# A change to a kernel

A Trainium2 kernel in raw Bass. Each change is traced through the code before it is run; then its result is given, and at the end why.

## The inputs

From the reference program:

~~~python
kernel_name = 'mk_prb_d1_jaxref_r4_0c5936'
_drawn_inputs = setup_inputs
def setup_inputs(seed: int=0):
    np.random.seed(seed)
    _w = jnp.asarray
    def _L0_attn_setup():
        import jax, jax.numpy as jnp
        import numpy as np
        HIDDEN = 512
        KEY = 512
        EPS = 1e-05
        key = jax.random.key(seed)
        k1, k2, k3 = jax.random.split(key, 3)
        B, S = (4, 512)
        x = jax.random.normal(k1, (B, S, HIDDEN), dtype=jnp.float32)
        bq = 1.0 / np.sqrt(HIDDEN)
        qkv = jax.random.uniform(k2, (HIDDEN, KEY * 3), minval=-bq, maxval=bq, dtype=jnp.float32)
        bo = 1.0 / np.sqrt(KEY)
        o_proj = jax.random.uniform(k3, (KEY, HIDDEN), minval=-bo, maxval=bo, dtype=jnp.float32)
        gamma = jnp.ones((HIDDEN,), dtype=jnp.float32)
        beta = jnp.zeros((HIDDEN,), dtype=jnp.float32)
        return {'x': x, 'qkv': qkv, 'o_proj': o_proj, 'gamma': gamma, 'beta': beta}
    _L0_attn_in = _L0_attn_setup()
    def _L0_ffn_setup():
        import jax, jax.numpy as jnp
        import numpy as np
        def _sparsify_2to4(h):
            B, S, I = h.shape
            g = h.reshape(B, S, I // 4, 4)
            a = jnp.abs(g)
            _, idx = jax.lax.top_k(a, 2)
            pos = jnp.arange(4)
            mask = (pos == idx[..., 0:1]) | (pos == idx[..., 1:2])
            return (g * mask.astype(g.dtype)).reshape(B, S, I)
        key = jax.random.key(seed)
        k1, k2, k3, k4 = jax.random.split(key, 4)
        B, S, H, I = (4, 512, 512, 2048)
        x = jax.random.normal(k1, (B, S, H), dtype=jnp.float32)
        w_gate = jax.random.normal(k2, (H, I), dtype=jnp.float32) / np.sqrt(H)
        w_up = jax.random.normal(k3, (H, I), dtype=jnp.float32) / np.sqrt(H)
        w_down = jax.random.normal(k4, (I, H), dtype=jnp.float32) / np.sqrt(I)
        return {'x': x, 'w_gate': w_gate, 'w_up': w_up, 'w_down': w_down}
    _L0_ffn_in = _L0_ffn_setup()
    _d = {'L0_attn_x': _L0_attn_in['x'], 'L0_attn_qkv': _L0_attn_in['qkv'], 'L0_attn_o_proj': _L0_attn_in['o_proj'], 'L0_attn_gamma': _L0_attn_in['gamma'], 'L0_attn_beta': _L0_attn_in['beta'], 'L0_ffn_w_gate': _L0_ffn_in['w_gate'], 'L0_ffn_w_up': _L0_ffn_in['w_up'], 'L0_ffn_w_down': _L0_ffn_in['w_down']}
    _x0 = _d['L0_attn_x']
    _d['L0_attn_x'] = jax.random.normal(jax.random.fold_in(jax.random.key(seed), 1), (1, 2048, 512), dtype=_x0.dtype)
    del _x0
    return _d
def setup_inputs(seed=0):
    import zlib
    import numpy as np
    out = dict(_drawn_inputs(seed))
    spreads = {'L0_attn_gamma': (1.0, 0.6), 'L0_attn_beta': (0.0, 0.526)}
    factors = {'L0_attn_qkv': 3.124, 'L0_attn_o_proj': 2.993}
    for name, (base, spread) in spreads.items():
        noise = np.random.default_rng([zlib.crc32(name.encode()), seed]).standard_normal(out[name].shape)
        drawn = base * np.exp(spread * noise) if base else spread * noise
        out[name] = jnp.asarray(drawn.astype(out[name].dtype))
    for name, factor in factors.items():
        out[name] = (out[name] * factor).astype(out[name].dtype)
    return out
~~~

## The kernel

This version passes the check below. Parts that the changes do not touch are left out, as marked.

~~~python
import concourse.bass as bass
from concourse import mybir
from contextlib import ExitStack
ALU = mybir.AluOpType
ACT = mybir.ActivationFunctionType
AX = mybir.AxisListType
F32 = mybir.dt.float32
F32R = mybir.dt.float32r
BF16 = mybir.dt.bfloat16
P = 128
W = 512
EPS = 1e-5
MASKED = -3.0e38
A11, A12, A22, S3, S1, S2, S4 = range(7)
B11, B21, B22, T1, T2, T3, T4 = range(7)
NOP = 7
def attention_ffn(nc, x, x_t, qkv_t, o_proj, gamma, beta, w_units, w_down, out):
    _, S, D = x.shape
    KT = D // P
    NT = S // P
    NCH = S // W
    TC = W // P
    G = 4
    NJ = w_down.shape[0] // (G * P)
    SCALE = float(D) ** -0.5
# ... lines 26 to 33 left out
    row_stats_dram = nc.dram_tensor("row_stats", (NCH, 4, TC, P), F32, kind="Internal").ap()
    xn_dram = nc.dram_tensor("xn_t", (NCH, KT, P, W), F32, kind="Internal").ap()
    resid_dram = nc.dram_tensor("resid", (NT, P, D), F32, kind="Internal").ap()
    NQ = 2 * NJ
    NWU = NQ * 4
    NDU = NJ * 2
    NU = NWU + NDU
    wop_dram = nc.dram_tensor("w_operands", (NWU, P, 2 * NOP * P), F32, kind="Internal").ap()
    dwop_dram = nc.dram_tensor("down_operands", (NJ, 2, P, 2 * 2 * D), F32, kind="Internal").ap()
    def fills(kind, n):
        return [(kind, n, k) for k in range(KT)]
    qk, vo = fills("qk_weight", 0), fills("vo_weight", 0)
    xh, z, v = ([fills(kind, c) for c in range(NCH)] for kind in ("xh", "z", "v"))
    x_stats, x_rstd, x_scale, xh_pre, row_turn, xw_load, row_store, row_spread, xt_load, xn_store = (
        [(kind, c, 0) for c in range(NCH)] for kind in ("x_stats", "x_rstd", "x_scale", "xh_pre", "row_turn", "xw_load", "row_store",
                                                        "row_spread", "xt_load", "xn_store"))
# ... lines 50 to 60 left out
    before = {7: [z[2][0], *z[2][1:4]]}
# ... lines 62 to 90 left out
    def key_tiles(i):
        return [range(g, min(g + TC, i + 1)) for g in range(0, i + 1, TC)]
    RUNS = ((0, 24), (24, NU))
    def passes(step):
        kind, n, _ = step
        if kind in ("qk_weight", "vo_weight", "z", "v"):
            return 12
        if kind in ("scores", "attend"):
            return 3 * (n + 1)
        return 0
    def paced(a, b, run):
        first, last = run
        total, count = sum(passes(step) for step in steps[a:b]), last + 2 - first
        placed, gone, done = [], 0, 0
        for step in steps[a:b]:
            placed.append(step)
            gone += passes(step)
            while done < count and done * total < gone * count:
                placed.append(("unit", first + done, run is RUNS[1]))
                done += 1
        return placed
# ... lines 112 to 114 left out
    HEAD = 2
    turn_no, prod_no, split_no, group_no = {}, {}, {}, {}
    def groups_of(kind, i):
        ng = len(key_tiles(i))
        return range(0, min(HEAD, ng)) if kind == "head" else range(HEAD, ng)
# ... lines 120 to 122 left out
        elif kind in ("head", "attend"):
# ... lines 124 to 129 left out
        elif kind in ("qk_weight", "vo_weight", "z", "v"):
            prod_no[kind, n, k] = len(prod_no)
            split_no[kind, n, k] = len(split_no)
    PROD_RING, TURN_RING, PT_RING, STAGES = 4, 3, 2, 4
    with ExitStack() as ctx:
        def sem(name):
            return ctx.enter_context(nc.semaphore(name))
        KB = 1024
        base = (nc.sbuf_base + 31) // 32 * 32
        def at(name, offset, shape, dt):
            return nc.alloc_sbuf_tensor_at(name, shape, dt, offset=base + offset)
        bank = [ctx.enter_context(nc.psum_tensor(f"bank{b}", [P, W], F32)) for b in range(8)]
# ... lines 142 to 161 left out
        def stages(name, inside, shape, dt):
            return [[at(f"{name}{run}{s}", (o + inside) * KB, shape, dt) for s, o in enumerate(places)]
                    for run, places in enumerate(((24, 56, 88, 120), (128, 136, 144, 152)))]
# ... lines 165 to 172 left out
        acc = at("acc", 96 * KB, [P, 2 * TC, D], F32)
# ... lines 174 to 184 left out
        def small(name, cols, dt=F32):
            o = small_end[0]
            n = 1
            for c in cols:
                n *= c
            small_end[0] += (4 * n + 31) // 32 * 32
            return at(name, o, [P, *cols], dt)
# ... lines 192 to 204 left out
        affine_loaded = sem("affine_loaded")
        xw_loaded, xt_loaded = sem("xw_loaded"), [sem(f"xt_loaded{c}") for c in range(NCH)]
        row_stat_stored, spread_loaded = sem("row_stat_stored"), sem("spread_loaded")
        xn_stored = [sem(f"xn_stored{c}") for c in range(NCH)]
        w_loaded = [[sem(f"{m}_loaded{k}") for k in range(KT)] for m in ("wq", "wk", "wv", "wo")]
        w_hi_ready = [sem(f"{m}_hi_ready") for m in ("wq", "wk", "wv", "wo")]
        w_ready = [sem(f"{m}_ready") for m in ("wq", "wk", "wv", "wo")]
        wv_early_ready = sem("wv_early_ready")
        resid_stored = sem("resid_stored")
        rows_loaded = [sem("rows_loaded0"), sem("rows_loaded1")]
        consts_ready, pool_step = sem("consts_ready"), sem("pool_step")
        stats_ready, rstd_ready, rstd2_ready, scale_ready = sem("stats_ready"), sem("rstd_ready"), sem("rstd2_ready"), sem("scale_ready")
        rows_wide_ready, rows_turned, rows_copied = sem("rows_wide_ready"), sem("rows_turned"), sem("rows_copied")
        xn_ready, xh_scaled, xh_affine, xh_hi_ready, xh_ready = (sem(n) for n in ("xn_ready", "xh_scaled", "xh_affine", "xh_hi_ready", "xh_ready"))
        turn_full, turn_hi, turn_free = sem("turn_full"), sem("turn_hi"), sem("turn_free")
        prod_full, prod_hi, prod_free = sem("prod_full"), sem("prod_hi"), sem("prod_free")
        vec_step = sem("vec_step")
        max_ready, exp_ready, group_attended, rows_ready = sem("max_ready"), sem("exp_ready"), sem("group_attended"), sem("rows_ready")
        unit_loaded, unit_stored = [sem(f"unit_loaded{s}") for s in range(STAGES)], [sem(f"unit_stored{s}") for s in range(STAGES)]
        unit_step, unit_summed, unit_hi, unit_lo = sem("unit_step"), sem("unit_summed"), sem("unit_hi"), sem("unit_lo")
        X_loaded = [sem(f"X_loaded{o}") for o in (0, 1, 2)] + [sem("X_loaded_b12")]
        X_summed, X_hi_ready, X_ready = sem("X_summed"), sem("X_hi_ready"), sem("X_ready")
        wset_loaded = [sem("wset0_loaded"), sem("wset1_loaded")]
        dw_loaded, acc_loaded, out_stored = sem("dw_loaded"), sem("acc_loaded"), sem("out_stored")
        full = [sem("gate_full"), sem("up_full")]
        kept = [sem("gate_kept"), sem("up_kept")]
        summed = [sem("gate_summed"), sem("up_summed")]
        silu_ready, hid_ready, mag_ready = sem("silu_ready"), sem("hid_ready"), sem("mag_ready")
        pick_step, picked, hs_hi_ready, hs_ready = sem("pick_step"), sem("picked"), sem("hs_hi_ready"), sem("hs_ready")
        down_full, added = sem("down_full"), sem("added")
        PICK = 11
        X_ORDER = (B11, B21, T2, T3, T1, B22, T4)
        F_P1, F_P2, F_P6, F_P7, F_P5, F_P3, F_P4, FILLS = 1, 2, 3, 4, 5, 6, 7, 7
        N_Q = 2 * NQ
        ND = N_Q
        block = ctx.enter_context(nc.Block())
        def w_raw(m, k):
            return (raw if m < 2 else first_raw)[:, m % 2, k * W:(k + 1) * W]
        def pool_splits(m, k):
            return m == 2 and k in (0, KT - 1)
        def split_done(m, k):
            if pool_splits(m, k):
                return wv_early_ready, 1 if k == 0 else 2
            return w_ready[m], k if m == 2 else k + 1
        def is_down(u):
            return u >= NWU
        def run_of(u):
            return RUNS[1] if u >= RUNS[1][0] else RUNS[0]
        def in_run(u, run):
            return RUNS[run][0] <= u < RUNS[run][1]
        def stage_of(buffers, u):
            return buffers[0 if u < RUNS[0][1] else 1][u % STAGES]
        last_turn = {i: turn_no["probs", i, len(key_tiles(i)) - 1] + 1 for i in range(NT)}
        def a_tile(n, r):
            return hid_a[(2 * n + r) % 6]
        def b_tile(n, r):
            return hid_b[(2 * n + r) % 8]
        def unit_of(d, r):
            n = 2 * (d // 2) + r // 2
            return a_tile(n, r % 2) if d % 2 == 0 else b_tile(n, r % 2)
        down_half = [*range(ND - 2), ND - 1, ND - 2]
        def mag_at(i):
            return mag if i < ND - 2 else last_mag[i - (ND - 2)]
        def hs_hi_at(i):
            return hs_hi if i < ND - 2 else last_hi[i - (ND - 2)]
        def hs_lo_at(i):
            return hs_lo if i < ND - 2 else last_lo[i - (ND - 2)]
        def a_free(n):
            return G * (2 * ((n - 3) // 2) + 1) if n >= 3 else 0
        def b_free(n):
            return G * (2 * ((n - 4) // 2) + 2) if n >= 4 else 0
        @block.sync
        def _(sp):
            for k in range(KT):
                for m in (0, 1):
                    sp.dma_start(w_raw(m, k), qkv_tiles[m, k]).then_inc(w_loaded[m][k], 16)
            sp.dma_start(xw[:], x_chunks[0]).then_inc(xw_loaded, 16)
            sp.dma_start(gamma_t[:], gamma).then_inc(affine_loaded, 16)
            sp.dma_start(beta_t[:], beta).then_inc(affine_loaded, 16)
            for k in range(KT):
# ... lines 285 to 294 left out
            def load_unit(u):
                s = u % STAGES
                if u == 0:
                    sp.wait_ge(prod_full, prod_no["qk_weight", 0, KT - 1] + 1)
                    sp.wait_ge(rows_turned, 4)
                if u == RUNS[1][0]:
                    sp.wait_ge(prod_full, prod_no["z", NCH - 1, KT - 1] + 1)
# ... lines 302 to 308 left out
            def store_unit(u):
                s = u % STAGES
                sp.wait_ge(unit_lo, u + 1)
                if is_down(u):
                    dst = dwop_dram[(u - NWU) // 2, (u - NWU) % 2].rearrange("p (h x) -> p h x", h=2)
                    sp.dma_start(dst[:, 0, :], stage_of(d_hi, u)[:].bitcast(F32).rearrange("p r d -> p (r d)")).then_inc(unit_stored[s], 16)
                    sp.dma_start(dst[:, 1, :], stage_of(d_lo, u)[:].bitcast(F32).rearrange("p r d -> p (r d)")).then_inc(unit_stored[s], 16)
                else:
                    dst = wop_dram[u].rearrange("p (h x) -> p h x", h=2)
                    sp.dma_start(dst[:, 0, :], stage_of(u_hi, u)[:].bitcast(F32).rearrange("p o i -> p (o i)")).then_inc(unit_stored[s], 16)
                    sp.dma_start(dst[:, 1, :], stage_of(u_lo, u)[:].bitcast(F32).rearrange("p o i -> p (o i)")).then_inc(unit_stored[s], 16)
            def load_X(p, o, k0, c):
                sp.dma_start(X_raw[o][:], xn_dram[c, k0:k0 + 2].rearrange("k p w -> p k w")).then_inc(X_loaded[3 if o == T3 else o], 16)
            def load_set(n):
                q = n % NQ
                for m in range(4):
                    sp.dma_start(wset[n % 2][:, m, :, :, :].bitcast(F32).rearrange("p h o i -> p (h o i)"),
                                 wop_dram[4 * q + m]).then_inc(wset_loaded[n % 2], 16)
            def load_down(j):
                for h in range(2):
                    sp.dma_start(dw[:, h, :, :, :].bitcast(F32).rearrange("p s r d -> p (s r d)"), dwop_dram[j % NJ, h]).then_inc(dw_loaded, 16)
# ... lines 330 to 375 left out
        def _(pool):
            nc.gpsimd.memset(ident[:], 0.0).then_inc(pool_step, 1)
            nc.gpsimd.memset(causal[:], 0.0).then_inc(pool_step, 1)
            nc.gpsimd.memset(neg_half[:], -0.5).then_inc(pool_step, 1)
            pool.wait_ge(pool_step, 3)
            nc.gpsimd.affine_select(out=ident[:], in_=ident[:], compare_op=ALU.not_equal, fill=1.0, base=0,
                                    pattern=[[-1, P]], channel_multiplier=1).then_inc(consts_ready, 1)
            nc.gpsimd.affine_select(out=causal[:], in_=causal[:], compare_op=ALU.is_ge, fill=MASKED, base=0,
                                    pattern=[[-1, P]], channel_multiplier=1).then_inc(consts_ready, 1)
            done = 3
            def small_step(ins):
                nonlocal done
                done += 1
                ins.then_inc(pool_step, 1)
                pool.wait_ge(pool_step, done)
            for kind, n, k in steps:
                if kind == "x_rstd":
                    own = slice(n * TC, (n + 1) * TC)
                    pool.wait_ge(stats_ready, n + 1)
                    var, rstd = mean_var[:, own, 1], row_stat[:, n, 0, :, 0]
                    small_step(nc.gpsimd.tensor_scalar(var_eps[:, own], var, EPS, None, ALU.add))
                    nc.gpsimd.tensor_tensor(rstd, var_eps[:, own], neg_half[:], ALU.pow).then_inc(rstd_ready, 1)
                    pool.wait_ge(rstd_ready, n + 1)
                    small_step(nc.gpsimd.tensor_tensor(scaled_var[:, own], var, rstd, ALU.mult))
                    small_step(nc.gpsimd.tensor_tensor(norm_var[:, own], scaled_var[:, own], rstd, ALU.mult))
                    small_step(nc.gpsimd.tensor_scalar(norm_var_eps[:, own], norm_var[:, own], EPS, None, ALU.add))
                    nc.gpsimd.tensor_tensor(rstd2[:, own], norm_var_eps[:, own], neg_half[:], ALU.pow).then_inc(rstd2_ready, 1)
                elif kind == "split" and pool_splits(n, k):
                    pool.wait_ge(w_hi_ready[n], k + 1)
                    nc.gpsimd.tensor_tensor(turned[n][1][:, k, :], w_raw(n, k), turned[n][0][:, k, :].bitcast(F32),
                                            ALU.subtract).then_inc(wv_early_ready, 1)
                elif kind == "unit":
                    if in_run(n, k) and not is_down(n):
                        s, t = n % STAGES, stage_of(u_raw, n)
                        pool.wait_ge(unit_loaded[s], 16 * (n // STAGES + 1))
                        nc.gpsimd.tensor_tensor(t[:, S1, :], t[:, S3, :], t[:, A22, :], ALU.add).then_inc(unit_step, 1)
                        pool.wait_ge(unit_step, 3 * n + 1)
                        nc.gpsimd.tensor_tensor(t[:, S2, :], t[:, S1, :], t[:, A11, :], ALU.subtract).then_inc(unit_step, 1)
                        nc.gpsimd.tensor_tensor(t[:, S3, :], t[:, A11, :], t[:, S3, :], ALU.subtract).then_inc(unit_step, 1)
                        pool.wait_ge(unit_step, 3 * n + 3)
                        nc.gpsimd.tensor_tensor(t[:, S4, :], t[:, A12, :], t[:, S2, :], ALU.subtract).then_inc(unit_summed, 1)
                    u = n - 1
                    if in_run(u, k):
                        pool.wait_ge(unit_hi, u + 1)
                        if is_down(u):
                            nc.gpsimd.tensor_tensor(stage_of(d_lo, u)[:], stage_of(d_raw, u)[:], stage_of(d_hi, u)[:].bitcast(F32),
                                                    ALU.subtract).then_inc(unit_lo, 1)
                        else:
                            nc.gpsimd.tensor_tensor(stage_of(u_lo, u)[:], stage_of(u_raw, u)[:], stage_of(u_hi, u)[:].bitcast(F32),
                                                    ALU.subtract).then_inc(unit_lo, 1)
            for d in range(ND):
                for r in range(G):
                    pool.wait_ge(hs_hi_ready, G * d + r + 1)
                    nc.gpsimd.tensor_tensor(hs_lo_at(d)[r][:], unit_of(down_half[d], r)[:], hs_hi_at(d)[:, r, :].bitcast(F32),
                                            ALU.subtract).then_inc(hs_ready, 1)
        @block.tensor
        def _(pe):
            def three(dst, pairs, **flags):
                for n, ((l_hi, l_lo), (r_hi, r_lo)) in enumerate(pairs):
                    pe.matmul(dst, l_hi, r_hi, start=(n == 0 and flags.get("first", True)), stop=False)
                    pe.matmul(dst, l_hi, r_lo, start=False, stop=False)
                    last = pe.matmul(dst, l_lo, r_hi, start=False, stop=(n == len(pairs) - 1 and flags.get("last", True)))
                return last
            def bank_of_product(no):
                if no >= PROD_RING:
                    pe.wait_ge(prod_free, no - PROD_RING + 1)
                return prod_bank[no % PROD_RING]
            def cols(t, k, a, b):
                return t[0][:, k, a:b], t[1][:, k, a:b]
            def product(kind, n, k, lhs, a, rhs, width=W):
                no = prod_no[kind, n, k]
                three(bank_of_product(no)[:, 0:width], [(cols(lhs, q, a, a + P), cols(rhs, q, 0, width)) for q in range(KT)]
                      ).then_inc(prod_full, 1)
            def turn_rows(n):
                no = turn_no["row_turn", n]
                if no >= TURN_RING:
                    pe.wait_ge(turn_free, no - TURN_RING + 1)
                pe.wait_ge(xn_ready, 2)
                pe.wait_ge(scale_ready, n + 1)
                pe.transpose(turn_bank[no % TURN_RING][0:4 * TC, 0:P], row_stat[:, n, :, :, :].rearrange("p v t o -> p (v t o)"),
                             ident[:]).then_inc(turn_full, 1)
            def turn_probs(n, g):
                no = turn_no["probs", n, g]
                dst_bank = turn_bank[no % TURN_RING]
                if no >= TURN_RING:
                    pe.wait_ge(turn_free, no - TURN_RING + 1)
                for b, t in enumerate(key_tiles(n)[g]):
                    last = pe.transpose(dst_bank[:, b * P:(b + 1) * P], raw[:, n % 2, t * P:(t + 1) * P], ident[:])
                last.then_inc(turn_full, 1)
            def attend_group(n, g):
                keys, slot = key_tiles(n)[g], group_no[n, g] % PT_RING
                pe.wait_ge(turn_free, turn_no["probs", n, g] + 1)
                three(o_bank[:], [((pT_hi[:, slot, b * P:(b + 1) * P], pT_lo[:, slot, b * P:(b + 1) * P]),
                                   (v_hi[g][:, b, :], v_lo[g][:, b, :])) for b, t in enumerate(keys)],
                      first=(g == 0), last=(g == len(key_tiles(n)) - 1)).then_inc(group_attended, 1)
# ... lines 471 to 533 left out
            def block_product(m, n, w_op, x_op, dst, first):
                for kt in range(2):
                    u = wset[n % 2][:, 2 * m + kt, :, w_op, :]
                    x_hi, x_lo = X_hi[x_op][:, kt, :], X_lo[x_op][:, kt, :]
                    pe.matmul(dst[:], u[:, 0, :], x_hi, start=(first and kt == 0), stop=False, skip_group_check=True)
                    pe.matmul(dst[:], u[:, 0, :], x_lo, start=False, stop=False, skip_group_check=True)
                    last = pe.matmul(dst[:], u[:, 1, :], x_hi, start=False, stop=(kt == 1), skip_group_check=True)
                last.then_inc(full[m], 1)
            def gate_up(n):
                X, Y, Z = bank[0:2], bank[2:4], bank[4:6]
                new_X = n % NQ == 0
                def X_wait(i):
                    if new_X:
                        pe.wait_ge(X_ready, NOP * (n // NQ) + i + 1)
                pe.wait_ge(wset_loaded[n % 2], 64 * (n // 2 + 1))
                X_wait(0)
                if n:
                    pe.wait_ge(silu_ready, 4 * (n - 1) + 3)
                block_product(0, n, A11, B11, X[0], True)
                if n:
                    pe.wait_ge(hid_ready, 4 * (n - 1) + 3)
                block_product(1, n, A11, B11, X[1], True)
                X_wait(1)
                for m in range(2):
                    if n:
                        pe.wait_ge(summed[m], 3 * (n - 1) + 1)
                    block_product(m, n, A12, B21, Y[m], True)
                X_wait(2)
# ... lines 562 to 565 left out
                for m in range(2):
                    if n:
                        pe.wait_ge(summed[m], 3 * (n - 1) + 3)
                    block_product(m, n, S3, T3, Z[m], True)
                X_wait(4)
                for m in range(2):
                    pe.wait_ge(kept[m], 3 * n + 2)
                    block_product(m, n, S1, T1, X[m], False)
                X_wait(5)
                for m in range(2):
                    pe.wait_ge(kept[m], 3 * n + 3)
                    block_product(m, n, S4, B22, X[m], False)
                X_wait(6)
                for m in range(2):
                    pe.wait_ge(summed[m], 3 * n + 2)
                    block_product(m, n, A22, T4, Z[m], False)
            def down(d):
                if d % 2 == 0:
                    pe.wait_ge(dw_loaded, 32 * (d // 2 + 1))
                for t in range(TC):
                    no = TC * d + t
                    if no >= 2:
                        pe.wait_ge(added, no - 1)
                    for r in range(G):
                        if t == 0:
                            pe.wait_ge(hs_ready, G * d + r + 1)
                        dst = bank[6 + no % 2][:]
                        s_hi, s_lo = hs_hi_at(d)[:, r, t * P:(t + 1) * P], hs_lo_at(d)[r][:, t * P:(t + 1) * P]
                        d_h, d_l = dw[:, r // 2, 0, r % 2, :], dw[:, r // 2, 1, r % 2, :]
                        pe.matmul(dst, s_hi, d_h, start=(r == 0), stop=False)
                        pe.matmul(dst, s_hi, d_l, start=False, stop=False)
                        last = pe.matmul(dst, s_lo, d_h, start=False, stop=(r == G - 1))
                    last.then_inc(down_full, 1)
            for n in range(N_Q + 2):
                if n < N_Q:
                    gate_up(n)
                if n == 1:
                    pe.wait_ge(rows_ready, NT)
                if n >= 2:
                    down(n - 2)
        @block.scalar
        def _(act):
            def exponentials(n):
                act.wait_ge(max_ready, n + 1)
                probs = raw[:, n % 2, 0:(n + 1) * P]
                nc.scalar.activation(probs, probs, ACT.Exp, bias=neg_max[:, n % 2:n % 2 + 1], scale=SCALE,
                                     accum_out=row_sum[:, n:n + 1]).then_inc(exp_ready, 1)
            def probs_hi(n, g):
                no, gno = turn_no["probs", n, g], group_no[n, g]
                act.wait_ge(turn_full, no + 1)
                if gno >= PT_RING:
                    act.wait_ge(group_attended, gno - PT_RING + 1)
                width = len(key_tiles(n)[g]) * P
                nc.scalar.copy(pT_hi[:, gno % PT_RING, 0:width], turn_bank[no % TURN_RING][:, 0:width]).then_inc(turn_hi, 1)
            def X_loads():
                act.wait_ge(prod_full, len(prod_no))
                for c in range(2):
                    act.wait_ge(xn_stored[c], 32)
                for o, k0, c in ((B11, 0, 0), (T3, 0, 1), (B22, 2, 1), (B21, 2, 0)):
                    act.dma_start(X_raw[o][:], xn_dram[c, k0:k0 + 2].rearrange("k p w -> p k w")).then_inc(X_loaded[3 if o == T3 else o], 16)
            def X_halves(p):
                for i, o in enumerate(X_ORDER):
                    if o in (B11, B21, B22):
                        act.wait_ge(X_loaded[o], 16 * (p + 1))
                    else:
                        act.wait_ge(X_summed, 4 * p + {T1: 1, T2: 2, T4: 3, T3: 4}[o])
                    if p:
                        act.wait_ge(full[1], FILLS * (NQ - 1) + i + 1)
                    nc.scalar.copy(X_hi[o][:], X_raw[o][:]).then_inc(X_hi_ready, 1)
            affines = 0
            exp_done = set()
            for kind, n, k in steps:
# ... lines 638 to 651 left out
                elif kind in ("qk_weight", "vo_weight", "z", "v"):
# ... lines 653 to 657 left out
                    if (kind, n, k) == ("v", NCH - 1, 0):
                        act.wait_ge(xn_ready, 2 * NCH)
                    nc.scalar.copy(dst[:, k, :], prod_bank[no % PROD_RING][:]).then_inc(prod_hi, 1)
                elif kind == "unit" and in_run(n - 1, k):
                    u = n - 1
                    if is_down(u):
                        act.wait_ge(unit_loaded[u % STAGES], 16 * (u // STAGES + 1))
                        nc.scalar.copy(stage_of(d_hi, u)[:], stage_of(d_raw, u)[:]).then_inc(unit_hi, 1)
                    else:
                        act.wait_ge(unit_summed, u + 1)
                        nc.scalar.copy(stage_of(u_hi, u)[:], stage_of(u_raw, u)[:]).then_inc(unit_hi, 1)
                elif kind == "xw_load":
                    act.wait_ge(stats_ready, n)
                    act.dma_start(xw[:], x_chunks[n]).then_inc(xw_loaded, 16)
                elif kind == "row_store":
                    act.wait_ge(rows_copied, n)
                    act.dma_start(row_stats_dram[n].rearrange("v t p -> (v t) p"), rows_turned_t[0:4 * TC, :]).then_inc(row_stat_stored, 16)
                elif kind == "row_spread":
                    act.wait_ge(row_stat_stored, 16 * n)
                    if n == 2:
                        act.wait_ge(xn_ready, 2 * n)
                    if n == NCH - 1:
                        for s in range(STAGES):
                            act.wait_ge(unit_stored[s], 32 * ((RUNS[0][1] - 1 - s) // STAGES + 1))
                    act.dma_start(spread[n][:], row_stats_dram[n].rearrange("v t p -> v (t p)").partition_broadcast(P)).then_inc(spread_loaded, 16)
                elif kind == "xt_load":
                    act.wait_ge(stats_ready, NCH)
                    for h in range(2):
# ... lines 686 to 711 left out
            X_halves(0)
            def snapshot(m, n, fill, src, dst, wait_hid, wait_hs):
                act.wait_ge(full[m], FILLS * n + fill)
                if wait_hid:
                    act.wait_ge(hid_ready, wait_hid)
                if wait_hs:
                    act.wait_ge(hs_ready, wait_hs)
                nc.scalar.copy(dst[:], src[:]).then_inc(kept[m], 1)
            def magnitude(i, r):
                nc.scalar.activation(mag_at(i)[:, r, :], unit_of(down_half[i], r)[:], ACT.Abs).then_inc(mag_ready, 1)
            def kept_hi(i):
                for r in range(G):
                    act.wait_ge(picked, G * i + r + 1)
                    nc.scalar.copy(hs_hi_at(i)[:, r, :], unit_of(down_half[i], r)[:]).then_inc(hs_hi_ready, 1)
            def last_silu(n):
                act.wait_ge(summed[0], 3 * n + 3)
                nc.scalar.activation(g_sum[1][:], g_sum[1][:], ACT.Silu).then_inc(silu_ready, 1)
            for n in range(N_Q):
                i = n - 2
                if i >= 0:
                    act.wait_ge(down_full, TC * i)
                    for r in range(G):
                        if r % 2 == 0:
                            act.wait_ge(hid_ready, 4 * (2 * (i // 2) + r // 2 + 1))
                        magnitude(i, r)
                snapshot(0, n, F_P1, bank[0], g_sum[0], 4 * (n - 1) + 1 if n else 0, 0)
                snapshot(1, n, F_P1, bank[1], a_tile(n, 0), 0, a_free(n))
                act.wait_ge(summed[0], 3 * n + 1)
                nc.scalar.activation(g_sum[0][:], g_sum[0][:], ACT.Silu).then_inc(silu_ready, 1)
                snapshot(0, n, F_P6, bank[0], g_sum[1], 4 * (n - 1) + 4 if n else 0, 0)
                snapshot(1, n, F_P6, bank[1], a_tile(n, 1), 0, 0)
# ... lines 743 to 746 left out
                if i >= 0:
                    kept_hi(i)
                act.wait_ge(summed[0], 3 * n + 2)
                nc.scalar.activation(g_sum[2][:], g_sum[2][:], ACT.Silu).then_inc(silu_ready, 1)
                act.wait_ge(full[0], FILLS * n + F_P3)
                if n:
                    act.wait_ge(hid_ready, 4 * (n - 1) + 3)
                nc.scalar.activation(g_sum[3][:], bank[0][:], ACT.Silu).then_inc(silu_ready, 1)
                if n < N_Q - 1:
                    last_silu(n)
                if n == NQ - 1:
                    X_halves(1)
            act.wait_ge(hid_ready, 4 * (N_Q - 1))
            act.wait_ge(full[1], FILLS * (N_Q - 1))
            magnitude(ND - 2, 0)
            magnitude(ND - 2, 1)
            act.wait_ge(hid_ready, 4 * (N_Q - 1) + 2)
            magnitude(ND - 2, 3)
            act.wait_ge(hid_ready, 4 * (N_Q - 1) + 3)
            magnitude(ND - 2, 2)
            last_silu(N_Q - 1)
            act.wait_ge(hid_ready, 4 * N_Q)
            act.wait_ge(full[1], FILLS * N_Q)
            for r in range(G):
                magnitude(ND - 1, r)
            kept_hi(ND - 2)
            kept_hi(ND - 1)
        @block.vector
        def _(dve):
            made = [0]
            def step(ins):
                made[0] += 1
                ins.then_inc(vec_step, 1)
                return made[0]
            def probs_lo(n, g):
                no = turn_no["probs", n, g]
                width, slot = len(key_tiles(n)[g]) * P, group_no[n, g] % PT_RING
                dve.wait_ge(turn_hi, group_no[n, g] + 1)
                nc.vector.tensor_tensor(pT_lo[:, slot, 0:width], turn_bank[no % TURN_RING][:, 0:width], pT_hi[:, slot, 0:width].bitcast(F32),
                                        ALU.subtract).then_inc(turn_free, 1)
            def row_over(c, row):
                src = row_bank[row][:].rearrange("p (o w) -> p o w", o=1) if c == 0 else spread[c][:, row:row + 1, :]
                return src.broadcast_to((P, 2, W))
            def X_sum(p, dst, a, b):
                nc.vector.tensor_tensor(X_raw[dst][:], X_raw[a][:], X_raw[b][:], ALU.subtract).then_inc(X_summed, 1)
            def X_lo_half(p, i):
                o = X_ORDER[i]
                dve.wait_ge(X_hi_ready, NOP * p + i + 1)
                nc.vector.tensor_tensor(X_lo[o][:], X_raw[o][:], X_hi[o][:].bitcast(F32), ALU.subtract).then_inc(X_ready, 1)
            def X_first(p):
                dve.wait_ge(X_loaded[B11], 16 * (p + 1))
                dve.wait_ge(X_loaded[3], 16 * (p + 1))
                if p:
                    dve.wait_ge(full[1], FILLS * (NQ - 1) + F_P5)
                X_sum(p, T1, T3, B11)
            def X_second(p):
                dve.wait_ge(X_loaded[B22], 16 * (p + 1))
                dve.wait_ge(X_summed, 4 * p + 1)
                X_sum(p, T2, B22, T1)
            def X_third(p):
                dve.wait_ge(X_loaded[B21], 16 * (p + 1))
                dve.wait_ge(X_summed, 4 * p + 2)
                if p:
                    dve.wait_ge(full[1], FILLS * (NQ - 1) + F_P4)
                X_sum(p, T4, B21, T2)
            def X_fourth(p):
                X_sum(p, T3, B22, T3)
            for kind, n, k in steps:
# ... lines 815 to 824 left out
                elif kind == "x_stats":
                    dve.wait_ge(vec_step, stats_made)
                    for t in range(TC):
                        last = nc.vector.bn_aggr(mean_var[:, n * TC + t, :], stats[:, t, :])
                    last.then_inc(stats_ready, 1)
                elif kind == "x_scale":
                    dve.wait_ge(rstd2_ready, n + 1)
# ... lines 832 to 841 left out
                elif kind == "x_rows":
                    dve.wait_ge(scale_ready, 1)
                    for row in (2, 3, 0, 1):
                        nc.vector.tensor_scalar(rows_wide[:, row, :, :], row_stat[:, 0, row, :, :].broadcast_to((P, TC, P)), 1.0, None,
                                                ALU.mult).then_inc(rows_wide_ready, 1)
                elif kind == "xh_pre":
                    dve.wait_ge(xt_loaded[n], 32)
                    if n:
                        dve.wait_ge(spread_loaded, 16 * n)
                    else:
                        dve.wait_ge(rows_turned, 2)
                    for h in range(2):
                        part = xh_raw[n][:, 2 * h:2 * h + 2, :]
                        done = step(nc.vector.tensor_tensor(part, xt_raw[n][h][:], row_over(n, 2), ALU.mult))
                        dve.wait_ge(vec_step, done)
                        nc.vector.tensor_tensor(part, part, row_over(n, 3), ALU.add).then_inc(xh_scaled, 1)
                elif kind == "xn":
                    if n == 0:
                        dve.wait_ge(rows_turned, 4)
                    t = xt_raw[n][k]
                    done = step(nc.vector.tensor_tensor(t[:], t[:], row_over(n, 0), ALU.mult))
                    dve.wait_ge(vec_step, done)
                    nc.vector.tensor_tensor(t[:], t[:], row_over(n, 1), ALU.add).then_inc(xn_ready, 1)
                elif kind == "row_turn":
                    no = turn_no[kind, n]
                    dve.wait_ge(turn_full, no + 1)
                    if n >= 2:
                        dve.wait_ge(row_stat_stored, 16 * (n - 1))
                    nc.vector.tensor_copy(rows_turned_t[0:4 * TC, :], turn_bank[no % TURN_RING][0:4 * TC, 0:P]).then_inc(turn_free, 1)
                    dve.wait_ge(turn_free, no + 1)
                    dve.sem_inc(rows_copied, 1)
                elif kind == "xh":
                    dve.wait_ge(xh_hi_ready, KT * n + k + 1)
                    nc.vector.tensor_tensor(xT_lo[n][:, k, :], xh_raw[n][:, k, :], xT_hi[n][:, k, :].bitcast(F32),
                                            ALU.subtract).then_inc(xh_ready, 1)
                elif kind in ("qk_weight", "vo_weight", "z", "v"):
                    no = prod_no[kind, n, k]
                    dst_hi, dst_lo = {"qk_weight": (mu_hi, mu_lo), "vo_weight": (vo_hi, vo_lo), "z": (zg_hi, zg_lo),
                                      "v": (v_hi[n], v_lo[n])}[kind]
                    dve.wait_ge(prod_hi, split_no[kind, n, k] + 1)
                    if (kind, n, k) == ("v", NCH - 1, 0):
                        dve.wait_ge(xn_stored[n], 32)
                    nc.vector.tensor_tensor(dst_lo[:, k, :], prod_bank[no % PROD_RING][:], dst_hi[:, k, :].bitcast(F32),
                                            ALU.subtract).then_inc(prod_free, 1)
                elif kind == "scores":
                    groups, slot, parts = key_tiles(n), n % 2, 0
# ... lines 888 to 891 left out
                    for g, keys in enumerate(groups):
# ... lines 893 to 896 left out
                        if full_w:
# ... lines 898 to 900 left out
                            if g < len(groups) - 1:
                                last.then_inc(prod_free, 1)
                    diagonal = raw[:, slot, n * P:(n + 1) * P]
                    nc.vector.tensor_tensor(diagonal, src[:, full_w:full_w + P], causal[:], ALU.add).then_inc(prod_free, 1)
                    dve.wait_ge(prod_free, prod_no[kind, n, len(groups) - 1] + 1)
                    done = step(nc.vector.reduce_max(part_max[:, slot, parts:parts + 1], diagonal, AX.X))
# ... lines 907 to 915 left out
                elif kind == "attend":
# ... lines 917 to 933 left out
                    nc.vector.scalar_tensor_tensor(out=rows[:, slot, :], in0=o_bank[:], scalar=inv_sum[:, n:n + 1],
                                                   in1=rows[:, slot, :], op0=ALU.mult, op1=ALU.add).then_inc(rows_ready, 1)
            def add_sum(m, n, src, fill, dst, snaps):
                dve.wait_ge(full[m], FILLS * n + fill)
                dve.wait_ge(kept[m], 3 * n + snaps)
                nc.vector.tensor_tensor(dst[:], src[:], dst[:], ALU.add).then_inc(summed[m], 1)
            def hidden(n, result, sums, silu, up):
                dve.wait_ge(silu_ready, 4 * n + result)
                if sums:
                    dve.wait_ge(summed[1], 3 * n + sums)
                nc.vector.tensor_tensor(up[:], silu[:], up[:], ALU.mult).then_inc(hid_ready, 1)
            def add_down(i, t):
                no, d = TC * i + t, down_half[i]
                tile = (d % 2) * TC + t
                if i % NQ < 2 and t == 0:
                    dve.wait_ge(acc_loaded, 16 * (i // NQ + 1))
                dve.wait_ge(down_full, no + 1)
                nc.vector.tensor_tensor(acc[:, tile, :], bank[6 + no % 2][:], acc[:, tile, :], ALU.add).then_inc(added, 1)
            def first_beats(i):
                dve.wait_ge(mag_ready, G * (i + 1))
                m = mag_at(i)
                nc.vector.tensor_tensor(beats_a[:], m[:, 0:G:2, :], m[:, 1:G:2, :], ALU.is_ge).then_inc(pick_step, 1)
                nc.vector.tensor_tensor(beats_b[:], m[:, 0:2, :], m[:, 2:4, :], ALU.is_ge).then_inc(pick_step, 1)
            def last_beats(i):
                m = mag_at(i)
                nc.vector.tensor_tensor(beats_c[:, 0, :], m[:, 0, :], m[:, 3, :], ALU.is_ge).then_inc(pick_step, 1)
                nc.vector.tensor_tensor(beats_c[:, 1, :], m[:, 1, :], m[:, 2, :], ALU.is_ge).then_inc(pick_step, 1)
            def count_beats(i):
                picks = i * PICK
                dve.wait_ge(pick_step, picks + 4)
                nc.vector.tensor_tensor(pair_sum[:], beats_b[:], beats_c[:], ALU.add).then_inc(pick_step, 1)
                dve.wait_ge(pick_step, picks + 5)
                nc.vector.tensor_tensor(beats_b[:, 0, :], beats_b[:, 0, :], beats_c[:, 1, :], ALU.add).then_inc(pick_step, 1)
                nc.vector.tensor_tensor(beats_b[:, 1, :], beats_b[:, 1, :], beats_c[:, 0, :], ALU.add).then_inc(pick_step, 1)
                dve.wait_ge(pick_step, picks + 7)
                nc.vector.tensor_tensor(pair_sum[:, 0, :], pair_sum[:, 0, :], beats_a[:, 0, :], ALU.add).then_inc(pick_step, 1)
                nc.vector.tensor_tensor(pair_sum[:, 1, :], pair_sum[:, 1, :], beats_a[:, 0, :], ALU.subtract).then_inc(pick_step, 1)
                nc.vector.tensor_tensor(beats_b[:, 0, :], beats_a[:, 1, :], beats_b[:, 0, :], ALU.subtract).then_inc(pick_step, 1)
                nc.vector.tensor_tensor(beats_b[:, 1, :], beats_b[:, 1, :], beats_a[:, 1, :], ALU.add).then_inc(pick_step, 1)
                dve.wait_ge(pick_step, picks + PICK)
            def keep(i, r):
                wins, bound, rule = ((pair_sum[:, 0, :], 2.0, ALU.is_ge), (pair_sum[:, 1, :], 1.0, ALU.is_ge),
                                     (beats_b[:, 0, :], 0.0, ALU.is_ge), (beats_b[:, 1, :], 1.0, ALU.is_le))[r]
                h = unit_of(down_half[i], r)
                nc.vector.scalar_tensor_tensor(out=h[:], in0=wins, scalar=bound, in1=h[:], op0=rule, op1=ALU.mult).then_inc(picked, 1)
            def last_block(n):
                add_sum(0, n, bank[4], F_P4, g_sum[1], 3)
                add_sum(1, n, bank[5], F_P4, a_tile(n, 1), 3)
                hidden(n, 4, 3, g_sum[1], a_tile(n, 1))
            for n in range(N_Q):
# ... lines 984 to 1001 left out
                hidden(n, 2, 2, g_sum[2], b_tile(n, 1))
                dve.wait_ge(full[1], FILLS * n + F_P3)
                dve.wait_ge(silu_ready, 4 * n + 3)
                if b_free(n):
                    dve.wait_ge(hs_ready, b_free(n))
                if n == 1:
                    dve.wait_ge(resid_stored, 16 * NT)
                nc.vector.tensor_tensor(b_tile(n, 0)[:], g_sum[3][:], bank[1][:], ALU.mult).then_inc(hid_ready, 1)
                if n < N_Q - 1:
                    last_block(n)
# ... lines 1012 to 1017 left out
                    X_fourth(1)
                    dve.wait_ge(X_summed, 8)
                    X_lo_half(1, 0)
                    add_down(i, 2)
                    X_lo_half(1, 1)
                    X_lo_half(1, 2)
                    add_down(i, 3)
                    for o in range(3, NOP):
                        X_lo_half(1, o)
                elif picks and n < N_Q - 1:
                    for t in range(TC):
                        add_down(i, t)
            i = ND - 3
            first_beats(i + 1)
            last_block(N_Q - 1)
            last_beats(i + 1)
            add_down(i, 0)
            count_beats(i + 1)
            keep(i + 1, 0)
            add_down(i, 1)
            for r in range(1, G):
                keep(i + 1, r)
            add_down(i, 2)
            dve.wait_ge(picked, G * (i + 2))
            first_beats(i + 2)
            add_down(i, 3)
            last_beats(i + 2)
            count_beats(i + 2)
            for r in range(G):
                keep(i + 2, r)
            for t in range(TC):
                add_down(i + 1, t)
            for t in range(TC):
                add_down(i + 2, t)
INPUTS = ["L0_attn_x", "x_t", "L0_attn_qkv", "L0_attn_o_proj", "L0_attn_gamma", "L0_attn_beta",
          "w_units", "L0_ffn_w_down"]
def kernel(**inputs):
    import numpy as np
    import concourse.bacc as bacc
    from concourse.bass_utils import run_bass_kernel_spmd
    given = {name: np.asarray(a) for name, a in inputs.items()}
    x = given["L0_attn_x"]
    def unit_blocks(w):
        blocks = w.reshape(2, 2, P, 4, P, 2, 2).transpose(3, 5, 1, 2, 6, 0, 4)
        return np.stack([blocks[:, :, :, :, 0, 0], blocks[:, :, :, :, 0, 1], blocks[:, :, :, :, 1, 1], blocks[:, :, :, :, 1, 0]], axis=4)
# ... lines 1063 to 1075 left out
    for name in INPUTS:
        a = np.ascontiguousarray(laid[name])
        arrays[name] = a
        args.append(nc.dram_tensor(name, a.shape, mybir.dt.from_np(a.dtype), kind="ExternalInput").ap())
    result = nc.dram_tensor("result", x.shape, F32, kind="ExternalOutput").ap()
# ... lines 1081 to 1084 left out
~~~

## The check

Each version is built for the chip and then run in the instruction-level simulator with its race detector on. The run must end, and the outputs must be finite and agree with the reference within bounds. A version can fail by a data race, a semaphore race, a deadlock, NaN or inf, wrong values, a read of memory that it has not written, or a refusal by the build. The simulator fills memory that was never written with NaN and refuses most reads of bytes that still belong to an earlier tile.

## Change 1, to the kernel above

~~~diff
--- before.py
+++ after.py
@@ -214,7 +214,7 @@
         rows_loaded = [sem("rows_loaded0"), sem("rows_loaded1")]
         consts_ready, pool_step = sem("consts_ready"), sem("pool_step")
         stats_ready, rstd_ready, rstd2_ready, scale_ready = sem("stats_ready"), sem("rstd_ready"), sem("rstd2_ready"), sem("scale_ready")
-        rows_wide_ready, rows_turned, rows_copied = sem("rows_wide_ready"), sem("rows_turned"), sem("rows_copied")
+        rows_wide_ready, rows_turned = sem("rows_wide_ready"), sem("rows_turned")
         xn_ready, xh_scaled, xh_affine, xh_hi_ready, xh_ready = (sem(n) for n in ("xn_ready", "xh_scaled", "xh_affine", "xh_hi_ready", "xh_ready"))
         turn_full, turn_hi, turn_free = sem("turn_full"), sem("turn_hi"), sem("turn_free")
         prod_full, prod_hi, prod_free = sem("prod_full"), sem("prod_hi"), sem("prod_free")
@@ -231,6 +231,7 @@
         summed = [sem("gate_summed"), sem("up_summed")]
         silu_ready, hid_ready, mag_ready = sem("silu_ready"), sem("hid_ready"), sem("mag_ready")
         pick_step, picked, hs_hi_ready, hs_ready = sem("pick_step"), sem("picked"), sem("hs_hi_ready"), sem("hs_ready")
+        last_hs_ready = sem("last_hs_ready")
         down_full, added = sem("down_full"), sem("added")
         PICK = 11
         X_ORDER = (B11, B21, T2, T3, T1, B22, T4)
@@ -269,6 +270,8 @@
             return hs_hi if i < ND - 2 else last_hi[i - (ND - 2)]
         def hs_lo_at(i):
             return hs_lo if i < ND - 2 else last_lo[i - (ND - 2)]
+        def down_bank(i, t):
+            return bank[((6, 7, 2, 3), (0, 1, 4, 5), (6, 7, 2, 3))[i - (ND - 3)][t] if i >= ND - 3 else 6 + (TC * i + t) % 2]
         def a_free(n):
             return G * (2 * ((n - 3) // 2) + 1) if n >= 3 else 0
         def b_free(n):
@@ -423,7 +426,7 @@
                         else:
                             nc.gpsimd.tensor_tensor(stage_of(u_lo, u)[:], stage_of(u_raw, u)[:], stage_of(u_hi, u)[:].bitcast(F32),
                                                     ALU.subtract).then_inc(unit_lo, 1)
-            for d in range(ND):
+            for d in range(ND - 2):
                 for r in range(G):
                     pool.wait_ge(hs_hi_ready, G * d + r + 1)
                     nc.gpsimd.tensor_tensor(hs_lo_at(d)[r][:], unit_of(down_half[d], r)[:], hs_hi_at(d)[:, r, :].bitcast(F32),
@@ -579,18 +582,34 @@
                 for m in range(2):
                     pe.wait_ge(summed[m], 3 * n + 2)
                     block_product(m, n, A22, T4, Z[m], False)
-            def down(d):
-                if d % 2 == 0:
-                    pe.wait_ge(dw_loaded, 32 * (d // 2 + 1))
-                for t in range(TC):
-                    no = TC * d + t
+            def bank_free(i, t):
+                no, last = TC * i + t, N_Q - 1
+                if i < ND - 3 or (i == ND - 3 and t < 2):
                     if no >= 2:
                         pe.wait_ge(added, no - 1)
+                elif i == ND - 3:
+                    pe.wait_ge(summed[t - 2], 3 * last + 1)
+                elif i == ND - 2:
+                    if t == 0:
+                        pe.wait_ge(silu_ready, 4 * last + 3)
+                    elif t == 1:
+                        pe.wait_ge(hid_ready, 4 * last + 3)
+                    else:
+                        pe.wait_ge(summed[t - 2], 3 * last + 3)
+                else:
+                    pe.wait_ge(added, TC * (ND - 3) + t + 1)
+            def down(i):
+                if i % 2 == 0:
+                    pe.wait_ge(dw_loaded, 32 * (i // 2 + 1))
+                for t in range(TC):
+                    bank_free(i, t)
+                    dst = down_bank(i, t)[:]
                     for r in range(G):
-                        if t == 0:
-                            pe.wait_ge(hs_ready, G * d + r + 1)
-                        dst = bank[6 + no % 2][:]
-                        s_hi, s_lo = hs_hi_at(d)[:, r, t * P:(t + 1) * P], hs_lo_at(d)[r][:, t * P:(t + 1) * P]
+                        if t == 0 and i < ND - 2:
+                            pe.wait_ge(hs_ready, G * i + r + 1)
+                        elif t == 0:
+                            pe.wait_ge(last_hs_ready, G * (i - (ND - 2)) + r + 1)
+                        s_hi, s_lo = hs_hi_at(i)[:, r, t * P:(t + 1) * P], hs_lo_at(i)[r][:, t * P:(t + 1) * P]
                         d_h, d_l = dw[:, r // 2, 0, r % 2, :], dw[:, r // 2, 1, r % 2, :]
                         pe.matmul(dst, s_hi, d_h, start=(r == 0), stop=False)
                         pe.matmul(dst, s_hi, d_l, start=False, stop=False)
@@ -670,7 +689,7 @@
                     act.wait_ge(stats_ready, n)
                     act.dma_start(xw[:], x_chunks[n]).then_inc(xw_loaded, 16)
                 elif kind == "row_store":
-                    act.wait_ge(rows_copied, n)
+                    act.wait_ge(turn_free, turn_no["row_turn", n] + 1)
                     act.dma_start(row_stats_dram[n].rearrange("v t p -> (v t) p"), rows_turned_t[0:4 * TC, :]).then_inc(row_stat_stored, 16)
                 elif kind == "row_spread":
                     act.wait_ge(row_stat_stored, 16 * n)
@@ -764,12 +783,13 @@
             magnitude(ND - 2, 3)
             act.wait_ge(hid_ready, 4 * (N_Q - 1) + 3)
             magnitude(ND - 2, 2)
+            act.wait_ge(full[1], FILLS * N_Q)
+            for r in range(G - 1):
+                magnitude(ND - 1, r)
+            kept_hi(ND - 2)
             last_silu(N_Q - 1)
             act.wait_ge(hid_ready, 4 * N_Q)
-            act.wait_ge(full[1], FILLS * N_Q)
-            for r in range(G):
-                magnitude(ND - 1, r)
-            kept_hi(ND - 2)
+            magnitude(ND - 1, G - 1)
             kept_hi(ND - 1)
         @block.vector
         def _(dve):
@@ -868,8 +888,6 @@
                     if n >= 2:
                         dve.wait_ge(row_stat_stored, 16 * (n - 1))
                     nc.vector.tensor_copy(rows_turned_t[0:4 * TC, :], turn_bank[no % TURN_RING][0:4 * TC, 0:P]).then_inc(turn_free, 1)
-                    dve.wait_ge(turn_free, no + 1)
-                    dve.sem_inc(rows_copied, 1)
                 elif kind == "xh":
                     dve.wait_ge(xh_hi_ready, KT * n + k + 1)
                     nc.vector.tensor_tensor(xT_lo[n][:, k, :], xh_raw[n][:, k, :], xT_hi[n][:, k, :].bitcast(F32),
@@ -948,7 +966,7 @@
                 if i % NQ < 2 and t == 0:
                     dve.wait_ge(acc_loaded, 16 * (i // NQ + 1))
                 dve.wait_ge(down_full, no + 1)
-                nc.vector.tensor_tensor(acc[:, tile, :], bank[6 + no % 2][:], acc[:, tile, :], ALU.add).then_inc(added, 1)
+                nc.vector.tensor_tensor(acc[:, tile, :], down_bank(i, t)[:], acc[:, tile, :], ALU.add).then_inc(added, 1)
             def first_beats(i):
                 dve.wait_ge(mag_ready, G * (i + 1))
                 m = mag_at(i)
@@ -1027,24 +1045,33 @@
                 elif picks and n < N_Q - 1:
                     for t in range(TC):
                         add_down(i, t)
+            def kept_lo(i, r):
+                dve.wait_ge(hs_hi_ready, G * i + r + 1)
+                nc.vector.tensor_tensor(hs_lo_at(i)[r][:], unit_of(down_half[i], r)[:], hs_hi_at(i)[:, r, :].bitcast(F32),
+                                        ALU.subtract).then_inc(last_hs_ready, 1)
             i = ND - 3
             first_beats(i + 1)
-            last_block(N_Q - 1)
             last_beats(i + 1)
-            add_down(i, 0)
             count_beats(i + 1)
             keep(i + 1, 0)
-            add_down(i, 1)
             for r in range(1, G):
                 keep(i + 1, r)
-            add_down(i, 2)
+                kept_lo(i + 1, r - 1)
+            kept_lo(i + 1, G - 1)
+            last_block(N_Q - 1)
+            add_down(i, 0)
+            add_down(i, 1)
             dve.wait_ge(picked, G * (i + 2))
             first_beats(i + 2)
-            add_down(i, 3)
             last_beats(i + 2)
             count_beats(i + 2)
-            for r in range(G):
+            keep(i + 2, 0)
+            for r in range(1, G):
                 keep(i + 2, r)
+                kept_lo(i + 2, r - 1)
+            kept_lo(i + 2, G - 1)
+            add_down(i, 2)
+            add_down(i, 3)
             for t in range(TC):
                 add_down(i + 1, t)
             for t in range(TC):
~~~

### Trace

1. The hunks, in order.
 - `rows_copied` is removed and `last_hs_ready` is added.
 - `down_bank(i, t)` is new: banks (6,7,2,3), (0,1,4,5), (6,7,2,3) for the last three halves, otherwise 6 + no%2.
 - Pool's `hs_lo` loop shrinks to `range(ND - 2)`.
 - On PE, `bank_free` and `down(i)` replace the `added, no - 1` wait and the `hs_ready` waits of the last two halves.
 - ACT `row_store` waits on `turn_free`.
 - The ACT tail moves magnitudes (15, 0..2) and `kept_hi(14)` ahead of `last_silu`.
 - DVE `row_turn` loses its wait and `sem_inc`.
 - `add_down` reads `down_bank`.
 - The DVE tail is reordered and gains `kept_lo`.

2. Constants. `NJ` = 2048/512 = 4, so NQ = 8, N_Q = ND = 16, and `down_half` = 0..13, 15, 14. PE issues gate_up(15), down(13), down(14), down(15).

3. Does `row_store` still follow its copy? The copy carries `.then_inc(turn_free, 1)`, and the old `rows_copied` was raised only after `turn_free >= no + 1`. ACT now waits on `turn_free, turn_no["row_turn", n] + 1`, the same threshold. The printed increments of `turn_free` are all on DVE (the row copy and `probs_lo`), in one queue. The next overwrite of `rows_turned_t` still waits `row_stat_stored, 16 * (n - 1)`. This closes.

4. PSUM for down(13).
 - t=0 is no 52, bank 6, waiting `added >= 51`, so no 50, the last user of bank 6, is consumed. t=1 waits 52, which covers no 51 on bank 7.
 - t=2 takes bank 2 after `summed[0] >= 46`, and t=3 takes bank 3 after `summed[1] >= 46`. The same thresholds guard gate_up's own rewrite of Y, `3 * (n - 1) + 1`. Y's readers are thus done.

5. PSUM for down(14) and down(15).
 - Bank 0 waits `silu_ready >= 63`. The third silu is the one reading `bank[0]`.
 - Bank 1 waits `hid_ready >= 63`, the product that reads `bank[1]`.
 - Banks 4 and 5 wait `summed >= 48`, the F_P4 sums of `last_block(15)`.
 - down(15) waits `added >= 53 + t`, and add 13,t consumed exactly banks 6, 7, 2, 3. Each group begins with `start=(r == 0)`, and the earlier groups ended with `stop=(kt == 1)`. No bank conflict appears.

6. Can the tail deadlock?
 - `first_beats(14)` needs `mag_ready` 60. ACT gives it after `hid_ready` 63, which DVE made inside its loop.
 - ACT then waits `full[1]` 112. gate_up(15) needs `summed` 47, also from the loop.
 - `keep(14, 0)` raises `picked` to 57, `kept_hi(14)` raises `hs_hi_ready` to 57, and `kept_lo(14, 0)` proceeds.
 - After four of these, ACT enters `last_silu(15)` while DVE runs `last_block(15)`, giving `summed[0]` 48, `silu_ready` 64 and `hid_ready` 64. Magnitude (15,3) brings `mag_ready` to 64 for `first_beats(15)`.
 - down(13) needs `hs_ready` up to 56, which Pool's 14 trips supply. down(15) needs `last_hs_ready` 5..8, raised before add 13,2, and then `added` 55 and 56. The chain is acyclic.

7. Are the operands of the early magnitudes ready? Half index 15 is `unit_of(14)`: a_tile(14,0), (14,1), (15,0), (15,1). Only the last belongs to `last_block(15)`, and its magnitude still waits `hid_ready` 64. Tile slots 4, 5, 0, 1 are distinct. The allocations of `last_mag`, `last_hi` and `last_lo` are left out, so overlap with buffers live in `last_block` cannot be tested. The kept wait `full[1]` 112 still precedes their writes for index 15 and `kept_hi(14)`.

8. `kept_lo` takes two SBUF tensors and writes SBUF, legal on DVE. Its inputs are ordered by `hs_hi_ready`, itself after `picked`. `first_beats(15)` still waits `picked` 60.

9. The accumulator: which order joined adds to one `acc` tile, and does it survive? `tile = (d % 2) * TC + t`. For i=13, d=13, giving tiles 4..7. For i=14, `down_half[14]` = 15, giving tiles 4..7 again. So add 14,t reads what add 13,t wrote. Both run on DVE, and `add_down` itself waits only for `down_full`.

10. In the old code PE's wait supplied the order: down(14), t=2 is no 58 and waited `added >= 57`, which covers add 13,2 (the 55th) and reached DVE through `down_full` 59. For t=3, no 59 waited 58, covering the 56th.

11. In the new code `bank_free(14, t)` waits on `silu_ready`, `hid_ready` and `summed` only, and `last_hs_ready` 1..4 is raised before any add of half 13. So `down_full` 57..60 can be reached without add 13,2 or 13,3 having run. Does another wait close it?
 - Tiles 4 and 5: adds 13,0 and 13,1 precede `keep(15, r)`. `kept_lo(15, r)` waits `hs_hi_ready` 61..64, which ACT raises after those `picked` increments. DVE is strict FIFO, so later completions follow the two adds. Closed.
 - Tiles 6 and 7: the DVE queue is add 13,2; 13,3; 14,0; 14,1; 14,2; 14,3. The only waits among them are `down_full` 55..60. Add 14,2 reads `acc[:, 6, :]` with nothing awaiting the write by add 13,2, and add 14,3 does the same on tile 7 after 13,3.

12. Does queue order suffice? The Trainium skill's Vector-engine text says that the drain does not make a same-engine read-after-write safe and that a semaphore is the ordering. It also measures that one intervening DVE operation removed the stale read on silicon, and here three intervene, so real values may come out right. The race detector, however, looks for ordering, and this kernel awaits its own DVE results elsewhere: `dve.wait_ge(vec_step, done)`, `dve.wait_ge(pick_step, picks + 7)`, and the self-wait on `prod_free` in scores.

13. Other `acc` pairs: half 15 has d=14, tiles 0..3, last touched by half 12. Its PE wait on `added` 53+t lies past 52. Closed. `added` keeps the same order of tiles for any store threshold in the left-out SP lines.

14. Weighing: banks, semaphore counts and the tail's waits close. What remains is the dropped `added` dependency, leaving adds 13,2→14,2 and 13,3→14,3 on `acc` tiles 6 and 7 without a semaphore between them. The absence is independent of schedule. The forecast is a data race reported on `acc`; the doubt is whether queue order with operations between counts for the detector.

Verdict before the run: it fails with a data race (chance of passing: 24 in 100).

### Result

The version failed with a data race.

~~~text
RaceCondition: Single-core race (core 0)
READ(acc_167) without proper synchronization with prior op WRITE(acc_167) which is DVE instruction #834, but this READ is only synchronized with DVE instructions through #831.
Prior Instruction I-8301 : DVE TensorTensor wait:S[down_full]>=55 out=[dt.float32@acc_167_set+3072:[[4096, 128], [1, 512]]] in=[dt.float32@bank2_set:[[512, 128], [1, 512]], dt.float32@acc_167_set+3072:[[4096, 128], [1, 512]]] op=AluOpType.add  update:S[added]++1
Current Instruction I-8309 : DVE TensorTensor wait:S[down_full]>=59 out=[dt.float32@acc_167_set+3072:[[4096, 128], [1, 512]]] in=[dt.float32@bank4_set:[[512, 128], [1, 512]], dt.float32@acc_167_set+3072:[[4096, 128], [1, 512]]] op=AluOpType.add  update:S[added]++1
~~~

## Trying a fix

Step 11 found this: offset 3072 is column 6 * 512 of `acc`, so `down_full` 55 marks add 13,2 (DVE #834) and 59 marks add 14,2, ordered only through #831. Tile 7 repeats it. `add_down` must await the earlier `added` count.

~~~diff
--- before.py
+++ after.py
@@ -966,4 +966,6 @@
                 if i % NQ < 2 and t == 0:
                     dve.wait_ge(acc_loaded, 16 * (i // NQ + 1))
+                if i == ND - 2:
+                    dve.wait_ge(added, no - TC + 1)
                 dve.wait_ge(down_full, no + 1)
                 nc.vector.tensor_tensor(acc[:, tile, :], down_bank(i, t)[:], acc[:, tile, :], ALU.add).then_inc(added, 1)
~~~

For half 14 the wait is `added` 53 + t, which is the count of add 13,t on the same tile, so tiles 4 to 7 are all ordered. Those adds stand earlier in the DVE queue and need nothing from half 14, so no deadlock arises. Only DVE adds to `added`. Half 15 is already ordered through PE. The remaining risk is a later race over left-out allocations or store waits. Chance of passing: 88 in 100.

The patched version passed the check.

The run confirms that the waits close both joined pairs and that the changed tail then passes the simulator's check; the patched version was not run on a chip. It cures the fault and keeps the reordering. At t=0 and t=1 the new wait is redundant, since step 11 found those tiles ordered.

## Why change 1 failed

The rule comes from the detector's message: a DVE read needs synchronization with the prior DVE write, and queue order is not enough. Before the change, PE's `pe.wait_ge(added, no - 1)` freed a bank and also ordered the adds on `acc`. On a chip, harm is unlikely: three operations intervene, and the Trainium skill measured that one is enough, though for other operations.

The trace in hindsight. The forecast was right, and for the real cause. Step 11 decided it, with step 9 for the shared tiles and step 10 for the lost `added` chain.

One wording in step 9 is too wide: "`add_down` itself waits only for `down_full`". It also waits `acc_loaded` when `i % NQ < 2 and t == 0`; 13 % 8 = 5 and 14 % 8 = 6 do not reach it, so the conclusion holds. Step 5's "the earlier groups ended with `stop=(kt == 1)`" is true of the `gate_up` groups that down(14) follows; the groups before down(15), on banks 6, 7, 2 and 3, are those of down(13) and ended with `stop=(r == G - 1)`. They are closed too, so step 5's conclusion stands.

Step 12's doubt is settled: intervening operations do not count for the detector. Steps 6 and 7 rested partly on left-out loop lines and allocations; the patched version's pass agrees with them. The t=3 pair of step 14 is not in the message; the patched version waits for it too, at 56.

To carry over. When a wait such as `added` is dropped or replaced by one that only frees another bank, check whether the old wait also ordered other accesses to the same memory, such as two accumulating adds on one SBUF tile. For a Vector engine read of what an earlier Vector instruction wrote, queue order alone does not satisfy this race detector.
